# A change to a kernel

A Trainium2 kernel in raw Bass. Each change is traced through the code before it is run; then its result is given, and at the end why.

## The inputs

From the reference program:

~~~python
kernel_name = 'mk_decoder_postln_d1_seqx_r4_f9fe51'
~~~

The reference program's inputs, by name, type and shape:

~~~text
x: float32 [32, 100, 256]
ctx_1024: float32 [32, 361, 256]
mask_1xSxS2_ik1: int32 [1, 100, 361]
L0_attn_W_q: float32 [256, 256]
L0_attn_W_k: float32 [256, 256]
L0_attn_W_v: float32 [256, 256]
L0_attn_W_o: float32 [256, 256]
L0_attn_W_down_kv: float32 [256, 64]
L0_attn_W_up_k: float32 [64, 256]
L0_attn_W_up_v: float32 [64, 256]
L0_xattn_Wq: float32 [64, 256]
L0_xattn_bq: float32 [64]
L0_xattn_Wk: float32 [64, 256]
L0_xattn_bk: float32 [64]
L0_xattn_Wv: float32 [64, 256]
L0_xattn_bv: float32 [64]
L0_xattn_Wo: float32 [256, 64]
L0_xattn_bo: float32 [256]
L0_ffn_Wg: float32 [256, 16]
L0_ffn_bg: float32 [16]
L0_ffn_W1: float32 [16, 256, 1024]
L0_ffn_b1: float32 [16, 1024]
L0_ffn_W2: float32 [16, 1024, 256]
L0_ffn_b2: float32 [16, 256]
~~~

## The kernel

This version passes the check below. Parts that the changes do not touch are left out, as marked.

~~~python
from contextlib import ExitStack
import numpy as np
import concourse.bass as bass
from concourse import mybir
F32 = mybir.dt.float32
F32R = mybir.dt.float32r
I32 = mybir.dt.int32
U32 = mybir.dt.uint32
ALU = mybir.AluOpType
ACT = mybir.ActivationFunctionType
AX_X = mybir.AxisListType.X
P = 128
B, S, D = 32, 100, 256
DC = D // P
H, HD = 16, 16
HQ = 4
HP = P // HD
Q = H // HQ
STRIP = P // HQ
DL = 64
M = 361
MT = [(0, 128), (128, 128), (256, 105)]
DK = 64
E, HID = 16, 1024
HC = HID // P
T = B * S
CAP = -(-T // E)
HALF = CAP // 2
ROW = 260
GATE, TOK = D, D + 1
FAR = 1.0e6
MASKED = -1.0e30
EPS = 1e-5
LOOP0, LOOP1 = 4, 14
STEPS = 20
C_ID, C_DEC, C_TRI, C_HM, C_REV, C_TOK = 0, 128, 228, 328, 336, 368
C_ALL = 400
def constants():
    c = np.zeros((P, C_ALL), np.float32)
    i = np.arange(S)
    c[:, C_ID:C_ID + P] = np.eye(P)
    t = i.astype(np.float32)
    c[:S, C_DEC:C_DEC + S] = np.exp(np.float32(-0.01) * np.abs(t[:, None] - t[None, :])) / np.float32(16.0)
    c[:S, C_TRI:C_TRI + S] = i[:, None] <= i[None, :]
    c[:, C_HM:C_HM + HP] = np.arange(P)[:, None] // HD == np.arange(HP)[None, :]
    c[:, C_REV:C_REV + 2 * E] = np.tile(E - np.arange(E), 2)[None, :]
    c[:S, C_TOK:C_TOK + B] = i[:, None] + S * np.arange(B)[None, :]
    return c
def decoder_kernel(nc, a, out):
    ctx = ExitStack()
    with ctx:
        def sb(name, shape, dt=F32):
            return ctx.enter_context(nc.sbuf_tensor(name, shape, dt))
        def sem(name):
            return ctx.enter_context(nc.semaphore(name))
        bank = [ctx.enter_context(nc.psum_tensor(f"bank{i}", [P, 512], F32)) for i in range(8)]
# ... lines 57 to 81 left out
        bg = sb("bg", [S, E])
        mski = sb("mski", [S, M], I32)
        msk = sb("msk", [S, M])
        empty = sb("empty", [P, ROW])
        xT = sb("xT", [P, DC, 2 * S])
# ... lines 87 to 119 left out
        st2, mv2, ve2, rs2 = sb("st2", [S, 6]), sb("mv2", [S, 2]), sb("ve2", [S, 1]), sb("rs2", [S, 2])
        x2 = sb("x2", [S, 2, D])
        x2T = sb("x2T", [P, DC, S])
        lg = sb("lg", [S, 2, E])
        st3, mv3, ve3, rs3 = sb("st3", [S, 6]), sb("mv3", [S, 2]), sb("ve3", [S, 1]), sb("rs3", [S, 2])
        x3 = sb("x3", [S, 2, D])
        row = sb("row", [S, 2, ROW])
        lmax = sb("lmax", [S, 2])
# ... lines 128 to 155 left out
        slots = nc.dram_tensor("slots", [E * CAP, ROW], F32, kind="Internal").ap()
        l_w0, l_w, l_late, l_xT = sem("l_w0"), sem("l_w"), sem("l_late"), sem("l_xT")
        l_xN = [sem(f"l_xN{i}") for i in range(2)]
        l_cT = [sem(f"l_cT{i}") for i in range(2)]
# ... lines 160 to 167 left out
        s_bT, s_h, s_y = map(sem, "s_bT s_h s_y".split())
        e_q, e_v, e_exp, e_PT, e_x1T, e_qh, e_kv, e_vh, e_BT, e_B, e_o, e_x2T, e_le, e_row, e_x1, e_x2, e_x3 = map(
            sem, "e_q e_v e_exp e_PT e_x1T e_qh e_kv e_vh e_BT e_B e_o e_x2T e_le e_row e_x1 e_x2 e_x3".split())
        e_bT, e_h, e_hh, e_w2 = map(sem, "e_bT e_h e_hh e_w2".split())
        d_msk, d_wc, d_lat, d_max, d_rec, d_aT, d_z1, d_st1, d_mv1 = map(
            sem, "d_msk d_wc d_lat d_max d_rec d_aT d_z1 d_st1 d_mv1".split())
        d_B, d_nm, d_rv, d_z2, d_st2, d_mv2, d_lg, d_st3, d_mv3 = map(
            sem, "d_B d_nm d_rv d_z2 d_st2 d_mv2 d_lg d_st3 d_mv3".split())
        d_lmax, d_ld, d_key, d_kmax, d_oh, d_pose, d_pos, d_base, d_slot, d_seen, d_den, d_row = map(
            sem, "d_lmax d_ld d_key d_kmax d_oh d_pose d_pos d_base d_slot d_seen d_den d_row".split())
        d_hl, d_w2 = sem("d_hl"), sem("d_w2")
        d_zero, d_kh, d_kl, d_ql = map(sem, "d_zero d_kh d_kl d_ql".split())
        l_k = [sem(f"l_k{i}") for i in range(2)]
        d_h, d_yb, d_zf, d_stf, d_mvf, d_tok = map(sem, "d_h d_yb d_zf d_stf d_mvf d_tok".split())
        p_sub, p_zero, p_row0, p_set, p_ve1, p_rs1, p_sh1, p_ve2, p_rs2, p_sh2, p_ve3, p_rs3, p_sh3 = map(
            sem, "p_sub p_zero p_row0 p_set p_ve1 p_rs1 p_sh1 p_ve2 p_rs2 p_sh2 p_ve3 p_rs3 p_sh3".split())
        p_vef, p_rsf, p_yo = map(sem, "p_vef p_rsf p_yo".split())
        o_empty = sem("o_empty")
        o_x3 = [sem(f"o_x3{i}") for i in range(2)]
        o_row = [sem(f"o_row{i}") for i in range(2)]
        o_yo = [[sem(f"o_yo{i}{j}") for j in range(2)] for i in range(2)]
        class Step:
            def __init__(self, u, s):
                self.u, self.s = u, s
                self.peeled = isinstance(u, int)
            def live(self, k):
                return not self.peeled or 0 <= 2 * self.u + self.s - k < B
            def at(self, per, k, j):
                return self.u * (2 * per) + (per * (self.s - k) + j)
            def half_at(self, k):
                return self.u * 16 + (((self.s - k) // 2) + 1) * 16
            def par(self, k):
                return (self.s - k) % 2
            def pair_live(self, k):
                return not self.peeled or 0 <= self.u - k < B // 2
            def pair(self, k, per=1, j=1):
                return self.u * per + (j - k * per)
            def batch(self, k):
                return self.u * 2 + (self.s - k)
        def experts(eng, expert):
            for r in range(2):
                expert(0, r, r == 1, False, False)
            with eng.Fori(1, E // 2 - 1) as v:
                for r in range(2):
                    expert(v, r, True, True, False)
            for r in range(2):
                expert(E // 2 - 1, r, True, True, r == 1)
        def turns(eng, step):
            for u in range(LOOP0):
                for s in range(2):
                    step(Step(u, s))
            with eng.Fori(LOOP0, LOOP1) as u:
                for s in range(2):
                    step(Step(u, s))
            for u in range(LOOP1, STEPS):
                for s in range(2):
                    step(Step(u, s))
        N_W = 3
        N_LATE = 13
        N_SET = 11
        def waits(eng, *pairs):
            values = [v if isinstance(v, int) else eng.to_reg(v) for _, v in pairs]
            eng.wait_ge(l_w, 16 * N_W)
            for (s_, _), v in zip(pairs, values):
                eng.wait_ge(s_, v)
        block = ctx.enter_context(nc.Block())
        @block.sync
        def _(sp):
# ... lines 236 to 238 left out
            def load_xT(t0):
                sp.dma_start(xT[:, :, :], xT_v[:, :, bass.ds(t0, 2 * S)]).then_inc(l_xT, 16)
            def load_xN(b, i):
                sp.dma_start(xN[:, i, :], a["x"][bass.ds(b, 1), :, :].rearrange("o s d -> (o s) d")).then_inc(l_xN[i], 16)
            def load_cT(b, i):
                sp.dma_start(cT[:, i, :, :], ctx_v[:, :, bass.ds(b, 1), :].rearrange("p c o m -> p c (o m)")).then_inc(l_cT[i], 16)
            def load_w1(e, r):
                sp.dma_start(w1[:, r, :, :], a["w1"][bass.ds(e, 1), :, :].rearrange("o (c p) h -> p (o c) h", p=P)).then_inc(l_w1[r], 16)
            def load_w2(e, r):
                sp.dma_start(w2[:, r, :, :], a["w2"][bass.ds(e, 1), :, :].rearrange("o (c p) h -> p (o c) h", p=P)).then_inc(l_w2[r], 16)
            def load_b1(e, r):
                sp.dma_start(b1[:, r, :], a["b1"][bass.ds(e, 1), :, :].rearrange("o p j -> p (o j)")).then_inc(l_w1[r], 16)
            def load_b2(e, r):
                sp.dma_start(b2[:, r, :], a["b2"][bass.ds(e, 1), :].broadcast_to([HALF, D])).then_inc(l_bz[r], 16)
            def load_bx(e, r):
                sp.dma_start(bx[:, r, :, :], slots[bass.ds(e * CAP, CAP), :].rearrange("(i p) c -> p i c", p=HALF)).then_inc(l_bx[r], 16)
            def load_bz(e, r):
                sp.dma_start(bz[:, r, :, :], slots[bass.ds(e * CAP, CAP), :].rearrange("(i p) c -> p i c", p=HALF)).then_inc(l_bz[r], 16)
            def lay_out_keys(st, k):
                waits(sp, (d_kl, st.at(1, k, 1)), *[(s_S, st.at(Q, k + 2, Q))] * st.live(k + 2))
                for h in range(HP):
                    rows = slice(h * HD, (h + 1) * HD)
                    sp.dma_start(kM[rows, st.par(k), :, :, h, :].bitcast(F32), khl[rows, :, :, :].bitcast(F32)).then_inc(l_k[h // HQ], 16)
            n, sem_w = [0], [l_w]
            def w(dst, src):
                sp.dma_start(dst, src).then_inc(sem_w[0], 16)
                n[0] += 1
            for tile, name in ((wd, "wd"), (wkT, "wkT"), (wvT, "wvT")):
                sp.dma_start(tile[:, :, :], a[name].rearrange("(c p) n -> p c n", p=P)).then_inc(l_w0, 16)
            load_xT(0)
            w(cst[:, :], a["cst"])
            w(wq[:, :, :], a["wq"].rearrange("(c p) n -> p c n", p=P))
            w(wuk[:, :], a["wuk"])
            assert n[0] == N_W, n[0]
            sem_w[0] = l_late
            w(wuv[:, :], a["wuv"])
            w(mski[:, :], a["mask"])
            load_xN(0, 0)
            load_xN(1, 1)
            w(wo[:, :, :], a["wo"].rearrange("(c p) n -> p c n", p=P))
            w(xwq[:, :, :], a["xwqT"].rearrange("(c p) n -> p c n", p=P))
            w(xwkv[:, :, 0:DK], a["xwkT"].rearrange("(c p) n -> p c n", p=P))
            w(xwkv[:, :, DK:2 * DK], a["xwvT"].rearrange("(c p) n -> p c n", p=P))
            w(xbq[:, :], a["xbq"])
            w(xbkv[0:DK, :], a["xbk"])
            w(xbkv[DK:2 * DK, :], a["xbv"])
            w(xwo[0:DK, :], a["xwoT"])
            w(xwo[DK:DK + 1, :], a["xbo"])
            w(wg[:, :, :], a["wg"].rearrange("(c p) n -> p c n", p=P))
            w(bg[:, :], a["bg"].broadcast_to([S, E]))
            load_cT(0, 0)
            load_cT(1, 1)
            sp.wait_ge(d_zero, 1)
            lay_out_keys(Step(0, 0), 0)
            sp.wait_ge(s_q, 1)
            load_xT(2 * S)
            assert n[0] == N_W + N_LATE, n[0]
            def step(st):
                s = st.s
                if st.live(7):
                    sp.wait_ge(e_x3, st.at(1, 7, 1))
                    sp.dma_start(out_v[bass.ds(st.batch(7) * S, S), :], x3[:, st.par(7), :]).then_inc(o_x3[st.par(7)], 16)
                if st.live(3) and st.live(1):
                    sp.wait_ge(s_kv, st.at(1, 3, 1))
                    load_cT(st.batch(1), st.par(1))
                if st.live(2) and st.live(0):
                    sp.wait_ge(d_z1, st.at(1, 2, 1))
                    load_xN(st.batch(0), s)
                if st.live(-1):
                    if st.peeled and st.u == 0 and s == 0:
                        sp.wait_ge(p_zero, 1)
                    lay_out_keys(st, -1)
                if st.peeled and st.u == 1 and s == 0:
                    sp.wait_ge(p_set, N_SET)
                    sp.dma_start(slots.rearrange("(n p) c -> p n c", p=P),
                                 empty[:, :].rearrange("p (o c) -> p o c", o=1).broadcast_to([P, E * CAP // P, ROW])).then_inc(o_empty, 16)
                if st.peeled and st.u in (2, 3) and s == 0:
                    r = st.u - 2
                    load_w1(r, r)
                    load_b1(r, r)
                    load_w2(r, r)
                    load_b2(r, r)
                if s == 1 and st.pair_live(-2):
                    sp.wait_ge(s_q, st.pair(-1))
                    load_xT(st.batch(-3) * S)
# ... lines 324 to 329 left out
            def residual_rows(v, r):
                waits(sp, (d_zf, v * 4 + 2 * r), (d_tok, v * 2 + r))
                load_b2(v * 2 + (r + 1), 1 - r)
                load_bz(v * 2 + (r + 1), 1 - r)
            def follow(v, r, later):
                n1 = v * 2 + (r + 1)
                waits(sp, (s_bT, n1))
                load_bx(v * 2 + (2 + r), r)
                if later:
                    residual_rows(v, r)
                waits(sp, (s_h, v * 8 + (4 * r + 4)), (e_h, v * 4 + (2 * r + 2)), (d_h, v * 4 + (2 * r + 2)))
                load_w1(v * 2 + (2 + r), r)
                load_b1(v * 2 + (2 + r), r)
                waits(sp, (d_w2, n1))
                load_w2(v * 2 + (2 + r), r)
# ... lines 345 to 350 left out
            for r in range(2):
                for i in range(2):
                    sp.wait_ge(o_yo[r][i], 16 * (E // 2))
                sp.wait_ge(o_x3[r], 16 * (B // 2))
        @block.tensor
        def _(pe):
            mm = pe.matmul
            def wait_latest(*users):
                for there, s_, value in users:
                    if there:
                        pe.wait_ge(s_, value)
                        return
            pe.wait_ge(l_w0, 16 * 3)
            for c in range(DC):
                for w_, first in ((wkT, True), (wvT, False)):
                    for k in range(DC):
                        last = mm(M0[:, c * DL:(c + 1) * DL], w_[:, k, c * P:(c + 1) * P], wd[:, k, :],
                                  start=first and k == 0, stop=not first and k == DC - 1)
            last.then_inc(s_wc, 1)
            pe.wait_ge(d_wc, 1)
            pe.wait_ge(p_set, N_SET)
            def project_latent(p):
                pe.wait_ge(l_xT, p * 16)
                for c in range(DC):
                    i = mm(M1[0:DL, 0:2 * S], wc[:, c, :], xT[:, c, :], start=c == 0, stop=c == DC - 1)
                i.then_inc(s_lat, 1)
            def project_q():
                for o in range(DC):
                    for c in range(DC):
                        i = mm(M2[:, o * 2 * S:(o + 1) * 2 * S], wq[:, c, o * P:(o + 1) * P], xT[:, c, :],
                               start=c == 0, stop=c == DC - 1)
                i.then_inc(s_q, 1)
            def project_k(half_):
                for o in range(DC):
                    i = mm(M0[:, o * S:(o + 1) * S], wuk[:, o * P:(o + 1) * P], latT[:, half_ * S:(half_ + 1) * S],
                           start=True, stop=True)
                i.then_inc(s_k, 1)
            def context_values(st, *bank_free):
                waits(pe, *bank_free)
                for m, (m0, mn) in enumerate(MT):
                    i = pe.transpose(M1[0:mn, m * DK:(m + 1) * DK], kvT[DK:2 * DK, m0:m0 + mn],
                                     ident[DK:2 * DK, DK:2 * DK])
                i.then_inc(s_vh, 1)
            project_latent(1)
            pe.wait_ge(l_w, 16 * N_W)
            project_q()
            pe.wait_ge(d_lat, 1)
            project_k(0)
            pe.wait_ge(l_late, 16 * N_LATE)
            def project_v(half_, bank_):
                mm(bank_[0:S, 0:D], latT[:, half_ * S:(half_ + 1) * S], wuv[:, :], start=True, stop=True).then_inc(s_v, 1)
            def project_cross(st, k):
                pe.wait_ge(e_o, st.at(1, k, 1))
                mm(M1[0:S, 0:D], oT[:, :], xwo[:, :], start=True, stop=True).then_inc(s_wo2, 1)
            def cross_scores(st):
                pe.wait_ge(e_qh, st.at(1, 4, 1))
                mm(M0[0:S, 0:M], qhT[:, :], kvT[0:DK, :], start=True, stop=True).then_inc(s_B, 1)
            def slot0(st):
                s = st.s
                if st.live(3):
                    pe.wait_ge(l_cT[st.par(3)], st.half_at(3))
                    wait_latest((st.live(5), d_z2, st.at(1, 5, 1)),
                                (s == 0 and st.live(4), e_vh, st.at(1, 4, 1)), (s == 0 and st.pair_live(0), d_lat, st.pair(0)),
                                (st.live(1), e_v, st.at(1, 1, 1)))
                    for c in range(DC):
                        i = mm(M1[:, 0:M], xwkv[:, c, :], cT[:, st.par(3), c, :], start=c == 0, stop=c == DC - 1)
                    i.then_inc(s_kv, 1)
            def slot1(st):
                s = st.s
                if st.live(2):
                    pe.wait_ge(d_aT, st.at(1, 2, 1))
                    wait_latest((st.live(4), d_B, st.at(1, 4, 1)), (st.live(0), d_kl, st.at(1, 0, 1)), (st.live(3), d_z1, st.at(1, 3, 1)))
                    for c in range(DC):
                        i = mm(M0[0:S, 0:D], aT[:, c, :], wo[:, c, :], start=c == 0, stop=c == DC - 1)
                    i.then_inc(s_wo, 1)
                if st.live(6):
                    pe.wait_ge(e_x2, st.at(1, 6, 1))
# ... lines 428 to 430 left out
                    for c in range(DC):
                        i = pe.transpose(M2[:, c * S:(c + 1) * S], x2[:, st.par(6), c * P:(c + 1) * P], ident[0:S, 0:S])
                    i.then_inc(s_x2T, 1)
                if st.live(3):
# ... lines 435 to 438 left out
                    for c in range(DC):
                        i = pe.transpose(M1[:, c * S:(c + 1) * S], x1[:, st.par(3), c * P:(c + 1) * P], ident[0:S, 0:S])
                    i.then_inc(s_x1T, 1)
            def slot2(st):
# ... lines 443 to 451 left out
                    mm(places, ones[0:S, 0:S],
                       seen[:, :].rearrange("p (o e) -> p o e", o=1).broadcast_to([S, 2, E]), start=False, stop=False)
                    mm(M2[0:S, 2 * E:3 * E], ones[0:S, 0:S], oh[:, 0, :], start=False, stop=True).then_inc(s_cum, 1)
                if st.live(6):
                    pe.wait_ge(e_x2T, st.at(1, 6, 1))
                    for c in range(DC):
                        i = mm(M2[0:S, 0:E], x2T[:, c, :], wg[:, c, :], start=c == 0, stop=c == DC - 1)
                    i.then_inc(s_lg, 1)
                if st.live(3):
                    pe.wait_ge(e_x1T, st.at(1, 3, 1))
                    if st.live(-1):
                        pe.wait_ge(d_kl, st.at(1, -1, 1))
                    wait_latest((st.live(2), d_z1, st.at(1, 2, 1)), (True, d_B, st.at(1, 4, 1)))
                    for c in range(DC):
                        i = mm(M0[0:DK, 0:S], xwq[:, c, :], x1T[:, c, :], start=c == 0, stop=c == DC - 1)
                    i.then_inc(s_qh, 1)
            def next_latents(st):
                wait_latest((st.live(3), e_kv, st.at(1, 3, 1)), (st.live(1), e_v, st.at(1, 1, 1)))
                project_latent(st.pair(-1))
            def next_keys(st):
                if st.s == 1:
                    pe.wait_ge(d_lat, st.pair(-1))
                wait_latest((st.live(2), d_z1, st.at(1, 2, 1)), (st.live(4), d_B, st.at(1, 4, 1)),
                            (True, d_kl, st.at(1, 0, 1)))
                project_k(1 - st.s)
            def slot3_early(st):
                s = st.s
                if s == 0 and st.live(0):
                    wait_latest((st.live(3), e_vh, st.at(1, 3, 1)), (True, d_lat, st.pair(0)))
                    project_v(0, M1)
            def slot3(st):
                s = st.s
                if st.live(4):
                    pe.wait_ge(e_B, st.at(1, 4, 1))
                    wait_latest((s == 0 and st.pair_live(4), d_pose, st.pair(4)), (st.live(6), d_lg, st.at(1, 6, 1)),
                                (s == 1 and st.live(0), e_v, st.at(1, 0, 1)), (s == 0 and st.pair_live(0), d_ql, st.pair(0)),
                                (st.live(5), e_BT, st.at(1, 5, 1)))
                    for m, (m0, mn) in enumerate(MT):
                        i = pe.transpose(M2[0:mn, m * S:(m + 1) * S], pB[:, m0:m0 + mn], ident[0:S, 0:S])
                    i.then_inc(s_BT, 1)
            def ends(st):
                s = st.s
                if st.live(4):
                    pe.wait_ge(e_BT, st.at(1, 4, 1))
                if st.live(4):
                    wait_latest((s == 0 and st.live(0), e_v, st.at(1, 0, 1)),
                                (st.live(3), e_vh, st.at(1, 3, 1)), (s == 0 and st.live(5), d_z2, st.at(1, 5, 1)),
                                (st.live(5), e_o, st.at(1, 5, 1)))
                    for m, (m0, mn) in enumerate(MT):
                        i = mm(M1[0:DK + 1, 0:S], vh[0:mn, st.par(4), m, :], pBT[0:mn, m, :], start=m == 0, stop=m == 2)
                    i.then_inc(s_o, 1)
                if s == 1 and st.pair_live(-1):
                    if not st.live(4):
                        pe.wait_ge(e_v, st.at(1, 0, 1))
                    project_q()
                if s == 1 and st.live(4):
                    project_cross(st, 4)
                if s == 0 and st.live(-1):
                    if not st.live(4):
                        pe.wait_ge(d_ql, st.pair(0))
                    project_v(1, M2)
            def step(st):
                s = st.s
                for g, others in enumerate((slot0, slot1, slot2, slot3)):
                    if st.live(1):
                        pe.wait_ge(e_exp, st.at(Q, 1, g + 1))
                        if g >= 2 or st.live(2):
                            pe.wait_ge(e_PT, st.at(Q, 1, g - 1))
                        for j in range(HQ):
                            i = pe.transpose(psT[g % 2][0:S, j * S:(j + 1) * S], pr[:, g * HQ + j, :], ident[0:S, 0:S])
                        i.then_inc(s_PT, 1)
                    if g == 0 and s == 0 and st.live(4):
                        cross_scores(st)
                    if g == 0 and s == 1 and st.live(5):
                        project_cross(st, 5)
                    if g == 1 and s == 1 and st.pair_live(-1):
                        next_latents(st)
                    if g == 2 and st.live(-1):
                        next_keys(st)
                    if g == 3:
                        slot3_early(st)
                    if st.live(0):
                        if g == 0:
                            if s == 0:
                                pe.wait_ge(d_ql, st.pair(0))
                        if g < 2:
                            pe.wait_ge(l_k[g], st.at(16 * HQ, 0, 16 * HQ))
                        if g >= 2 or st.live(1):
                            pe.wait_ge(d_max, st.at(Q, 0, g - 1))
                        c, h0 = g // 2, HQ * (g % 2)
                        for q_, k_, first, end in ((qh, 0, True, False), (ql, 0, False, False), (qh, 1, False, True)):
                            i = mm(psS[g % 2][0:S, 0:HQ * S], q_[:, c, s * S:(s + 1) * S], kM[:, s, c, k_, h0:h0 + HQ, :],
                                   start=first, stop=end)
                        i.then_inc(s_S, 1)
                    if g == 0 and s == 1 and st.live(4):
                        cross_scores(st)
                    others(st)
                    if st.live(1):
                        pe.wait_ge(e_PT, st.at(Q, 1, g + 1))
                        if g == 0:
                            pe.wait_ge(e_v, st.at(1, 1, 1))
                            if st.live(2):
                                pe.wait_ge(d_aT, st.at(1, 2, 1))
                        for k in range(2):
                            for j in range(HQ):
                                rows = slice(j * STRIP, (j + 1) * STRIP)
                                cols = slice((k * DC + g // 2) * S, (k * DC + g // 2 + 1) * S)
                                of = vS[:, st.par(1), g * HQ + j, :] if k == 0 else onesS[:, g % 2, :]
                                i = mm(psO[rows, cols], of, pT[:, g % 2, j, :], start=g == k == 0, stop=g == Q - 1 and k == 1,
                                       tile_position=(0, j * STRIP))
                        i.then_inc(s_PV, 1)
                ends(st)
# ... lines 564 to 566 left out
            def rows_in(r, loaded):
                pe.wait_ge(l_bx[r], loaded)
                for c in range(DC):
                    for i in range(2):
                        k = c * 2 + i
                        ins = pe.transpose(psX[:, k * HALF:(k + 1) * HALF], bx[:, r, i, c * P:(c + 1) * P], ident[0:HALF, 0:HALF])
                ins.then_inc(s_bT, 1)
            rows_in(0, 16)
            def expert(v, r, old1, old2, last):
# ... lines 576 to 578 left out
                for q in range(HC // 2):
# ... lines 580 to 585 left out
                    i.then_inc(s_h, 1)
                if not last:
                    rows_in(1 - r, v * 16 + (16 if r == 0 else 32))
                if old1:
                    second_layer(v, r)
            def second_layer(v, r):
# ... lines 592 to 595 left out
                pe.wait_ge(d_w2, n)
                if not isinstance(v, int) or v * 2 + r > 2:
                    pe.wait_ge(d_yb, v * 2 + (r - 2))
                k = 1 - r
                for i in range(2):
                    rows = slice(i * HALF, (i + 1) * HALF)
                    for j in range(HC):
                        for h_, w_, first, end in ((hh, w2h, True, False), (hh, w2l, False, False), (hl, w2h, False, True)):
                            ins = mm(psY[k][0:HALF, i * D:(i + 1) * D], h_[:, k, j, rows], w_[:, k, j, :],
                                     start=j == 0 and first, stop=j == HC - 1 and end)
                ins.then_inc(s_y, 1)
            experts(pe, expert)
            second_layer(E // 2, 0)
        @block.scalar
        def _(act):
            def copy(dst, src):
                return act.activation(dst, src, ACT.Copy)
            def put_q(p):
                act.wait_ge(s_q, p)
                copy(qh[:, :, :].rearrange("p c t -> p (c t)"), M2[:, 0:DC * 2 * S]).then_inc(e_q, 1)
            def put_v(st, k, bank_):
                act.wait_ge(s_v, st.at(1, k, 1))
                for o in range(2):
                    i = copy(vS[:, st.par(k), :, :].rearrange("p (c o j) w -> p c o j w", c=DC, o=2)[:, :, o, :, o * HD:(o + 1) * HD],
                             bank_[0:S, 0:D].rearrange("p (c o j d) -> p c o j d", c=DC, o=2, j=HQ)[:, :, o, :, :])
                i.then_inc(e_v, 1)
            def normalise(dst, z, rs, s_sh, s_x, value, *free):
                waits(act, (s_sh, value), *free)
                act.activation(dst, z, ACT.Identity, bias=rs[:, 1:2], scale=rs[:, 0:1]).then_inc(s_x, 1)
            def put_context_values(st):
                act.wait_ge(s_vh, st.at(1, 3, 1))
                copy(vh[:, st.par(3), 0:2, 0:DK], M1[:, 0:2 * DK].rearrange("p (m d) -> p m d", m=2))
                copy(vh[0:MT[2][1], st.par(3), 2, 0:DK], M1[0:MT[2][1], 2 * DK:3 * DK]).then_inc(e_vh, 1)
            def probabilities(st, k, g):
                act.wait_ge(p_sub, st.at(Q, k, g + 1))
                if st.live(k + 1):
                    act.wait_ge(s_PT, st.at(Q, k + 1, g + 1))
                act.activation(pr[:, g * HQ:(g + 1) * HQ, :], sc[:, g * HQ:(g + 1) * HQ, :], ACT.Exp).then_inc(e_exp, 1)
            put_q(1)
            def step(st):
                s = st.s
                for g in range(Q):
                    if st.live(1):
                        act.wait_ge(s_PT, st.at(Q, 1, g + 1))
                        if g >= 2 or st.live(2):
                            act.wait_ge(s_PV, st.at(Q, 1, g - 1))
                        copy(pT[:, g % 2, :, :].rearrange("p h q -> p (h q)"), psT[g % 2][0:S, 0:HQ * S]).then_inc(e_PT, 1)
                    if g == 0:
                        if st.live(3):
                            act.wait_ge(s_kv, st.at(1, 3, 1))
                            if st.live(4):
                                act.wait_ge(s_B, st.at(1, 4, 1))
                            act.activation(kvT[:, :], M1[:, 0:M], ACT.Identity, bias=xbkv[:, :]).then_inc(e_kv, 1)
                        if st.live(3):
                            normalise(x1[:, st.par(3), :], z1[:, :], rs1, p_sh1, e_x1, st.at(1, 3, 1), *[(d_z2, st.at(1, 5, 1))] * st.live(5))
                        if st.live(1):
                            probabilities(st, 1, Q - 1)
                        if st.live(7):
                            normalise(x3[:, st.par(7), :], x2[:, st.par(7), :], rs3, p_sh3, e_x3, st.at(1, 7, 1),
                                      *[(o_x3[st.par(7)], st.half_at(9))] * st.live(9))
                    if g == 1:
                        if s == 0 and st.pair_live(4):
                            act.wait_ge(d_ld, st.pair(4))
                            act.activation(le[:, :, :], ld[:, :, :], ACT.Exp).then_inc(e_le, 1)
                        if st.live(6):
                            act.wait_ge(s_x2T, st.at(1, 6, 1))
                            copy(x2T[:, :, :].rearrange("p c q -> p (c q)"), M2[:, 0:DC * S]).then_inc(e_x2T, 1)
                        if st.live(3):
                            act.wait_ge(s_x1T, st.at(1, 3, 1))
                            copy(x1T[:, :, :].rearrange("p c q -> p (c q)"), M1[:, 0:DC * S]).then_inc(e_x1T, 1)
                        if st.live(4):
                            act.wait_ge(d_nm, st.at(1, 4, 1))
                            if st.live(5):
                                act.wait_ge(s_BT, st.at(1, 5, 1))
                            act.activation(pB[:, :], sB[:, :], ACT.Exp, bias=nmB[:, :], scale=0.125,
                                           accum_out=rsB[:, st.par(4):st.par(4) + 1]).then_inc(e_B, 1)
                        if st.live(7):
                            if st.live(9):
                                act.wait_ge(o_row[st.par(7)], st.half_at(9))
                            copy(row[:, st.par(7), 0:D], x2[:, st.par(7), :]).then_inc(e_row, 1)
                    if g == 2:
                        if st.live(3):
                            put_context_values(st)
                            act.wait_ge(s_qh, st.at(1, 3, 1))
                            act.activation(qhT[:, :], M0[0:DK, 0:S], ACT.Identity, bias=xbq[:, :]).then_inc(e_qh, 1)
                    if g == 3:
                        if s == 0 and st.live(0):
                            put_v(st, 0, M1)
                        if st.live(4):
                            act.wait_ge(s_BT, st.at(1, 4, 1))
                            copy(pBT[:, 0:2, :].rearrange("p m q -> p (m q)"), M2[:, 0:2 * S])
                            copy(pBT[0:MT[2][1], 2, :], M2[0:MT[2][1], 2 * S:3 * S]).then_inc(e_BT, 1)
                    if g == 1 and st.live(5):
                        normalise(x2[:, st.par(5), :], z2[:, :], rs2, p_sh2, e_x2, st.at(1, 5, 1),
                                  *[(e_row, st.at(1, 7, 1)), (e_x3, st.at(1, 7, 1))] * st.live(7))
                    if g >= 1 and st.live(0):
                        probabilities(st, 0, g - 1)
                if st.live(4):
                    act.wait_ge(s_o, st.at(1, 4, 1))
                    copy(oT[:, :], M1[0:DK + 1, 0:S]).then_inc(e_o, 1)
                if s == 0 and st.live(-1):
                    if st.live(1):
                        act.wait_ge(s_PV, st.at(Q, 1, Q))
                    put_v(st, -1, M2)
                if s == 1 and st.pair_live(-1):
                    put_q(st.pair(-1))
            turns(act, step)
            def rows_in(n, r):
                act.wait_ge(s_bT, n)
                copy(bxT[:, r, :, :].rearrange("p c t -> p (c t)"), psX[:, 0:DC * CAP]).then_inc(e_bT, 1)
            rows_in(1, 0)
            def expert(v, r, old1, old2, last):
                act.wait_ge(l_w1[r], v * 32 + 32)
                if old2:
                    act.wait_ge(s_y, v * 2 + (r - 1))
                for q in (0, 2):
                    act.wait_ge(s_h, v * 8 + (4 * r + q + 1))
                    if old1:
                        act.wait_ge(d_hl, v * 8 + (4 * r + q - 3))
                    for j in (2 * q, 2 * q + 1):
                        i = act.activation(hT[:, j, :], psH[q][:, (j % 2) * CAP:(j % 2 + 1) * CAP], ACT.Relu,
                                           bias=b1[:, r, j:j + 1])
                    i.then_inc(e_h, 1)
                    act.wait_ge(e_h, v * 4 + (2 * r + q // 2 + 1))
                    copy(hh[:, r, 2 * q:2 * q + 2, :], hT[:, 2 * q:2 * q + 2, :]).then_inc(e_hh, 1)
                    act.wait_ge(d_h, v * 4 + (2 * r + q // 2 + 1))
                    copy(hh[:, r, 2 * q + 2:2 * q + 4, :], hT[:, 2 * q + 2:2 * q + 4, :]).then_inc(e_hh, 1)
                if not last:
                    rows_in(v * 2 + (r + 2), 1 - r)
                act.wait_ge(l_w2[r], v * 16 + 16)
                copy(w2h[:, r, :, :], w2[:, r, :, :]).then_inc(e_w2, 1)
            experts(act, expert)
        @block.vector
        def _(dve):
            def normal_stats(z, stats, moments, s_z, n_z, s_st, s_mv, value):
                dve.wait_ge(s_z, n_z)
                dve.bn_stats(stats, z).then_inc(s_st, 1)
                waits(dve, (s_st, value))
                dve.bn_aggr(moments, stats).then_inc(s_mv, 1)
            dve.memset(kM[:, 0, :, :, :, :].bitcast(F32), 0.0).then_inc(d_zero, 1)
            dve.wait_ge(s_wc, 1)
            dve.tensor_copy(wc[:, :, :].rearrange("p c l -> p (c l)"), M0[:, 0:DC * DL]).then_inc(d_wc, 1)
            def put_latent(p):
                dve.wait_ge(s_lat, p)
                dve.tensor_copy(latT[:, :], M1[0:DL, 0:2 * S]).then_inc(d_lat, 1)
            def put_low_queries(p):
                dve.wait_ge(e_q, p)
                dve.tensor_tensor(ql[:, :, :].rearrange("p c t -> p (c t)"), M2[:, 0:DC * 2 * S],
                                  qh[:, :, :].rearrange("p c t -> p (c t)").bitcast(F32), ALU.subtract).then_inc(d_ql, 1)
            def put_keys(n):
                dve.wait_ge(s_k, n)
                if not isinstance(n, int) or n > 1:
                    for l_ in l_k:
                        dve.wait_ge(l_, n * (16 * HQ) - 16 * HQ)
                keys = M0[:, 0:DC * S].rearrange("p (c t) -> p c t", c=DC)
                dve.tensor_copy(kh, keys).then_inc(d_kh, 1)
                dve.wait_ge(d_kh, n)
                dve.tensor_tensor(kl, keys, kh.bitcast(F32), ALU.subtract).then_inc(d_kl, 1)
            def masked_scores(st):
                waits(dve, (s_B, st.at(1, 4, 1)), *[(e_B, st.at(1, 5, 1))] * st.live(5))
                dve.tensor_tensor_reduce(sB[:, :], M0[0:S, 0:M], msk[:, :], 1.0, -3.0e38, ALU.add, ALU.max,
                                         mxB[:, :]).then_inc(d_B, 1)
                dve.wait_ge(d_B, st.at(1, 4, 1))
                dve.tensor_scalar(nmB[:, :], mxB[:, :], -0.125, None, ALU.mult).then_inc(d_nm, 1)
            def second_residual(st, k):
                dve.wait_ge(e_B, st.at(1, k, 1))
                dve.reciprocal(rvB[:, :], rsB[:, st.par(k):st.par(k) + 1]).then_inc(d_rv, 1)
                dve.wait_ge(d_rv, st.at(1, k, 1))
                dve.wait_ge(s_wo2, st.at(1, k, 1))
                if st.live(k + 1):
                    dve.wait_ge(e_x2, st.at(1, k + 1, 1))
                dve.scalar_tensor_tensor(out=z2[:, :], in0=M1[0:S, 0:D], scalar=rvB[:, :], in1=x1[:, st.par(k), :],
                                         op0=ALU.mult, op1=ALU.add).then_inc(d_z2, 1)
            def second_stats(st, k):
                normal_stats(z2[:, :], st2[:, :], mv2[:, :], d_z2, st.at(1, k, 1), d_st2, d_mv2, st.at(1, k, 1))
            put_latent(1)
            dve.wait_ge(l_w, 16 * N_W)
            put_low_queries(1)
            put_keys(1)
            dve.wait_ge(l_late, 16 * N_LATE)
            dve.tensor_scalar(msk[:, :], mski[:, :], 0.0, MASKED, ALU.is_equal, ALU.mult).then_inc(d_msk, 1)
            def step(st):
                s = st.s
                if s == 0 and st.live(4):
                    masked_scores(st)
                for g in range(Q):
                    if g == 1 and s == 1 and st.pair_live(-1):
                        dve.wait_ge(s_v, st.at(1, 0, 1))
                        put_latent(st.pair(-1))
                    if st.live(0):
                        waits(dve, (s_S, st.at(Q, 0, g + 1)), *[(e_exp, st.at(Q, 1, g + 1))] * st.live(1))
                        for j in range(HQ):
                            h = g * HQ + j
                            i = dve.tensor_tensor_reduce(sc[:, h, :], psS[g % 2][0:S, j * S:(j + 1) * S], dec, 1.0, -3.0e38,
                                                         ALU.mult, ALU.max, mx[:, h:h + 1])
                        i.then_inc(d_max, 1)
                    if g == 0 and s == 1 and st.live(4):
                        masked_scores(st)
                    if g == 1 and not st.live(2) and st.live(-1):
                        put_keys(st.at(1, -1, 1))
                    if g == 1 and st.live(2):
                        dve.wait_ge(s_wo, st.at(1, 2, 1))
                        dve.wait_ge(l_xN[st.par(2)], st.half_at(2))
                        if st.live(3):
                            dve.wait_ge(e_x1, st.at(1, 3, 1))
                        dve.tensor_tensor(z1[:, :], M0[0:S, 0:D], xN[:, st.par(2), :], ALU.add).then_inc(d_z1, 1)
                        normal_stats(z1[:, :], st1[:, :], mv1[:, :], d_z1, st.at(1, 2, 1), d_st1, d_mv1, st.at(1, 2, 1))
                        if st.live(-1):
                            put_keys(st.at(1, -1, 1))
                    if g == 2 and st.live(6):
                        dve.wait_ge(s_lg, st.at(1, 6, 1))
                        dve.tensor_tensor(lg[:, s, :], M2[0:S, 0:E], bg[:, :], ALU.add).then_inc(d_lg, 1)
                        if st.live(7):
                            dve.wait_ge(p_sh3, st.at(1, 7, 1))
                        normal_stats(x2[:, s, :], st3[:, :], mv3[:, :], e_x2, st.at(1, 6, 1), d_st3, d_mv3, st.at(1, 6, 1))
                    if g == 2 and s == 0 and st.pair_live(4):
                        dve.wait_ge(s_cum, st.pair(4))
                        dve.tensor_tensor(pose[:, :, :], M2[0:S, E:3 * E].rearrange("p (s e) -> p s e", s=2), oh[:, :, :],
                                          ALU.mult).then_inc(d_pose, 1)
                        dve.tensor_tensor(seen[:, :], seen[:, :], oh[:, 0, :], ALU.add).then_inc(d_seen, 1)
                        dve.wait_ge(d_seen, st.pair(4, 2, 1))
                        dve.tensor_tensor(seen[:, :], seen[:, :], oh[:, 1, :], ALU.add).then_inc(d_seen, 1)
                        dve.wait_ge(d_pose, st.pair(4))
                        dve.tensor_reduce(pos[:, :], pose[:, :, :], AX_X, ALU.add).then_inc(d_pos, 1)
                        dve.wait_ge(d_pos, st.pair(4))
                        dve.tensor_scalar(over[:, :], pos[:, :], float(CAP), FAR, ALU.is_gt, ALU.mult)
                        dve.scalar_tensor_tensor(out=base[:, :], in0=kmax[:, :], scalar=-float(CAP), in1=pos[:, :],
                                                 op0=ALU.mult, op1=ALU.add).then_inc(d_base, 1)
                        dve.wait_ge(d_base, st.pair(4))
                        if st.pair_live(5):
                            for i in range(2):
                                dve.wait_ge(o_row[i], (st.pair(5)) * 16)
                        dve.scalar_tensor_tensor(out=slot[:, :], in0=base[:, :], scalar=float(E * CAP - 1), in1=over[:, :],
                                                 op0=ALU.add, op1=ALU.add).then_inc(d_slot, 1)
                        dve.wait_ge(e_le, st.pair(4))
                        dve.tensor_reduce(den[:, :], le[:, :, :], AX_X, ALU.add).then_inc(d_den, 1)
                        dve.wait_ge(d_den, st.pair(4))
                        dve.wait_ge(e_row, st.pair(4, 2, 2))
                        dve.reciprocal(row[:, :, GATE:GATE + 1], den[:, :].rearrange("p (s o) -> p s o", o=1)).then_inc(d_row, 1)
                        dve.tensor_copy(row[:, :, TOK:TOK + 1],
                                        tok[:, bass.ds(st.batch(8), 2)].rearrange("p (s o) -> p s o", o=1)).then_inc(d_row, 1)
                if s == 0 and st.live(4):
                    second_residual(st, 4)
                if st.live(1):
                    dve.wait_ge(s_PV, st.at(Q, 1, Q))
                    dve.reciprocal(rec[:, :], psO[:, DC * S:2 * DC * S]).then_inc(d_rec, 1)
                    dve.wait_ge(d_rec, st.at(1, 1, 1))
                    if st.live(2):
                        dve.wait_ge(s_wo, st.at(1, 2, 1))
                    dve.tensor_tensor(aT[:, :, :].rearrange("p c q -> p (c q)"), psO[:, 0:DC * S], rec[:, :],
                                      ALU.mult).then_inc(d_aT, 1)
                if s == 1 and st.pair_live(-1):
                    put_low_queries(st.pair(-1))
                if s == 1 and st.live(4):
                    second_residual(st, 4)
                if st.live(4):
                    second_stats(st, 4)
                if s == 1 and st.pair_live(3):
                    dve.wait_ge(d_lg, st.pair(3, 2, 2))
                    dve.tensor_reduce(lmax[:, :], lg[:, :, :], AX_X, ALU.max).then_inc(d_lmax, 1)
                    dve.wait_ge(d_lmax, st.pair(3))
                    dve.tensor_tensor(ld[:, :, :], lg[:, :, :],
                                      lmax[:, :].rearrange("p (s o) -> p s o", o=1).broadcast_to([S, 2, E]),
                                      ALU.subtract).then_inc(d_ld, 1)
                    dve.wait_ge(d_ld, st.pair(3))
                    dve.scalar_tensor_tensor(out=key[:, :, :], in0=ld[:, :, :], scalar=0.0, in1=rev,
                                             op0=ALU.is_ge, op1=ALU.mult).then_inc(d_key, 1)
                    dve.wait_ge(d_key, st.pair(3))
                    dve.tensor_reduce(kmax[:, :], key[:, :, :], AX_X, ALU.max).then_inc(d_kmax, 1)
                    dve.wait_ge(d_kmax, st.pair(3))
                    dve.tensor_tensor(oh[:, :, :], rev,
                                      kmax[:, :].rearrange("p (s o) -> p s o", o=1).broadcast_to([S, 2, E]),
                                      ALU.is_equal).then_inc(d_oh, 1)
            turns(dve, step)
            def expert(v, r, old1, old2, last):
# ... lines 871 to 890 left out
            def finish(v, r, more):
# ... lines 892 to 906 left out
                for i in range(2):
                    dve.scalar_tensor_tensor(out=zf[:, i, :], in0=yb[:, i, :], scalar=bz[:, k, i, GATE:GATE + 1],
                                             in1=bz[:, k, i, 0:D], op0=ALU.mult, op1=ALU.add).then_inc(d_zf, 1)
                for i in range(2):
                    dve.wait_ge(d_zf, v * 4 + (2 * r - 1 + i))
# ... lines 912 to 918 left out
        def _(pool):
# ... lines 920 to 934 left out
            def scale_and_shift(mv, ve, rs, s_mv, s_ve, s_rs, s_sh, value, used):
                pool.wait_ge(s_mv, value)
                pool.tensor_tensor(ve[:, :], mv[:, 1:2], epst[0:S, 0:1], ALU.add).then_inc(s_ve, 1)
                pool.wait_ge(s_ve, value)
                if used is not None:
                    pool.wait_ge(used, value - 1)
                pool.tensor_tensor(rs[:, 0:1], ve[:, :], half[0:S, 0:1], ALU.pow).then_inc(s_rs, 1)
                waits(pool, (s_rs, value))
                pool.tensor_scalar(rs[:, 1:2], mv[:, 0:1], rs[:, 0:1], -1.0, ALU.mult, ALU.mult).then_inc(s_sh, 1)
            def dispatch(st):
                waits(pool, (d_row, st.pair(4, 2, 2)), (d_slot, st.pair(4)), (o_empty, 16), (p_row0, 1))
                pool.indirect_dma_start(slots, bass.IndirectOffsetOnAxis(ap=slot[:, st.s:st.s + 1].bitcast(U32), axis=0),
                                        row[:, st.s, :], None, bounds_check=E * CAP - 1,
                                        oob_is_err=False).then_inc(o_row[st.s], 16)
            def step(st):
                s = st.s
                for g in range(Q):
                    if g == 1 and s == 1 and st.pair_live(4):
                        dispatch(st)
                    if st.live(0):
                        pool.wait_ge(d_max, st.at(Q, 0, g + 1))
                        quad = sc[:, g * HQ:(g + 1) * HQ, :]
                        pool.tensor_tensor(quad, quad,
                                           mx[:, g * HQ:(g + 1) * HQ].rearrange("p (h o) -> p h o", o=1).broadcast_to([S, HQ, S]),
                                           ALU.subtract).then_inc(p_sub, 1)
                    if g == 0 and st.live(5):
                        scale_and_shift(mv2, ve2, rs2, d_mv2, p_ve2, p_rs2, p_sh2, st.at(1, 5, 1), e_x2 if st.live(6) else None)
                    if g == 3 and st.live(2):
                        scale_and_shift(mv1, ve1, rs1, d_mv1, p_ve1, p_rs1, p_sh1, st.at(1, 2, 1), e_x1 if st.live(3) else None)
                if st.live(6):
                    scale_and_shift(mv3, ve3, rs3, d_mv3, p_ve3, p_rs3, p_sh3, st.at(1, 6, 1), e_x3 if st.live(7) else None)
                if s == 0 and st.pair_live(4):
                    dispatch(st)
            turns(pool, step)
            out_v = out.rearrange("b s d -> (b s) d")
            for i in range(2):
                pool.wait_ge(o_x3[i], 16 * (B // 2))
            def expert(v, r, old1, old2, last):
                m = v * 4 + 2 * r
# ... lines 974 to 979 left out
                for i in range(2):
                    waits(pool, (p_rsf, n), *[(o_yo[r][i], v * 16)] * old2)
                    pool.tensor_scalar(yo[:, r, i, :], zf[:, i, :], mvf[:, i, 0:1], rsf[:, i:i + 1],
                                       ALU.subtract, ALU.mult).then_inc(p_yo, 1)
                pool.wait_ge(d_tok, n)
                for i in range(2):
# ... lines 986 to 1004 left out
def kernel(**inputs):
    import concourse.bacc as bacc
    from concourse.bass_utils import run_bass_kernel_spmd
    arrays = layout(**{k: np.asarray(v) for k, v in inputs.items()})
    nc = bacc.Bacc("TRN2", target_bir_lowering=False, num_devices=1)
    aps = {k: nc.dram_tensor(f"in_{k}", v.shape, mybir.dt.from_np(v.dtype), kind="ExternalInput").ap()
           for k, v in arrays.items()}
    out = nc.dram_tensor("out_0", (B, S, D), F32, kind="ExternalOutput").ap()
    decoder_kernel(nc, aps, out)
    r = run_bass_kernel_spmd(nc, [{f"in_{k}": v for k, v in arrays.items()}], core_ids=[0])
    return r.results[0]["out_0"]
~~~

## The check

Each version is built for the chip and then run in the instruction-level simulator with its race detector on. The run must end, and the outputs must be finite and agree with the reference within bounds. A version can fail by a data race, a semaphore race, a deadlock, NaN or inf, wrong values, a read of memory that it has not written, or a refusal by the build. The simulator fills memory that was never written with NaN and refuses most reads of bytes that still belong to an earlier tile.

## Change 1, to the kernel above

~~~diff
--- before.py
+++ after.py
@@ -269,6 +269,8 @@
             w(cst[:, :], a["cst"])
             w(wq[:, :, :], a["wq"].rearrange("(c p) n -> p c n", p=P))
             w(wuk[:, :], a["wuk"])
+            sp.wait_ge(d_zero, 1)
+            lay_out_keys(Step(0, 0), 0)
             assert n[0] == N_W, n[0]
             sem_w[0] = l_late
             w(wuv[:, :], a["wuv"])
@@ -288,8 +290,6 @@
             w(bg[:, :], a["bg"].broadcast_to([S, E]))
             load_cT(0, 0)
             load_cT(1, 1)
-            sp.wait_ge(d_zero, 1)
-            lay_out_keys(Step(0, 0), 0)
             sp.wait_ge(s_q, 1)
             load_xT(2 * S)
             assert n[0] == N_W + N_LATE, n[0]
@@ -396,7 +396,6 @@
             project_q()
             pe.wait_ge(d_lat, 1)
             project_k(0)
-            pe.wait_ge(l_late, 16 * N_LATE)
             def project_v(half_, bank_):
                 mm(bank_[0:S, 0:D], latT[:, half_ * S:(half_ + 1) * S], wuv[:, :], start=True, stop=True).then_inc(s_v, 1)
             def project_cross(st, k):
@@ -477,6 +476,8 @@
             def slot3_early(st):
                 s = st.s
                 if s == 0 and st.live(0):
+                    if st.peeled and st.u == 0:
+                        pe.wait_ge(l_late, 16 * N_LATE)
                     wait_latest((st.live(3), e_vh, st.at(1, 3, 1)), (True, d_lat, st.pair(0)))
                     project_v(0, M1)
             def slot3(st):
@@ -622,6 +623,10 @@
             def normalise(dst, z, rs, s_sh, s_x, value, *free):
                 waits(act, (s_sh, value), *free)
                 act.activation(dst, z, ACT.Identity, bias=rs[:, 1:2], scale=rs[:, 0:1]).then_inc(s_x, 1)
+            def normalise_unrouted(st):
+                if st.live(7):
+                    normalise(x3[:, st.par(7), :], x2[:, st.par(7), :], rs3, p_sh3, e_x3, st.at(1, 7, 1),
+                              *[(o_x3[st.par(7)], st.half_at(9))] * st.live(9))
             def put_context_values(st):
                 act.wait_ge(s_vh, st.at(1, 3, 1))
                 copy(vh[:, st.par(3), 0:2, 0:DK], M1[:, 0:2 * DK].rearrange("p (m d) -> p m d", m=2))
@@ -650,9 +655,8 @@
                             normalise(x1[:, st.par(3), :], z1[:, :], rs1, p_sh1, e_x1, st.at(1, 3, 1), *[(d_z2, st.at(1, 5, 1))] * st.live(5))
                         if st.live(1):
                             probabilities(st, 1, Q - 1)
-                        if st.live(7):
-                            normalise(x3[:, st.par(7), :], x2[:, st.par(7), :], rs3, p_sh3, e_x3, st.at(1, 7, 1),
-                                      *[(o_x3[st.par(7)], st.half_at(9))] * st.live(9))
+                        if st.live(0):
+                            normalise_unrouted(st)
                     if g == 1:
                         if s == 0 and st.pair_live(4):
                             act.wait_ge(d_ld, st.pair(4))
@@ -699,6 +703,8 @@
                     put_v(st, -1, M2)
                 if s == 1 and st.pair_live(-1):
                     put_q(st.pair(-1))
+                if not st.live(0):
+                    normalise_unrouted(st)
             turns(act, step)
             def rows_in(n, r):
                 act.wait_ge(s_bT, n)
@@ -772,8 +778,9 @@
             dve.wait_ge(l_w, 16 * N_W)
             put_low_queries(1)
             put_keys(1)
-            dve.wait_ge(l_late, 16 * N_LATE)
-            dve.tensor_scalar(msk[:, :], mski[:, :], 0.0, MASKED, ALU.is_equal, ALU.mult).then_inc(d_msk, 1)
+            def put_mask():
+                dve.wait_ge(l_late, 16 * N_LATE)
+                dve.tensor_scalar(msk[:, :], mski[:, :], 0.0, MASKED, ALU.is_equal, ALU.mult).then_inc(d_msk, 1)
             def step(st):
                 s = st.s
                 if s == 0 and st.live(4):
@@ -834,6 +841,8 @@
                         dve.reciprocal(row[:, :, GATE:GATE + 1], den[:, :].rearrange("p (s o) -> p s o", o=1)).then_inc(d_row, 1)
                         dve.tensor_copy(row[:, :, TOK:TOK + 1],
                                         tok[:, bass.ds(st.batch(8), 2)].rearrange("p (s o) -> p s o", o=1)).then_inc(d_row, 1)
+                if st.peeled and st.u == 0 and s == 0:
+                    put_mask()
                 if s == 0 and st.live(4):
                     second_residual(st, 4)
                 if st.live(1):
~~~

### Trace

1. The diff, hunk by hunk.
   - Sync prologue: `sp.wait_ge(d_zero, 1)` and `lay_out_keys(Step(0, 0), 0)` move ahead of the 13 `l_late` loads. They touch kM half 0, khl, `l_k`, `d_kl` and `l_w`.
   - The same two lines leave their place before `sp.wait_ge(s_q, 1)`.
   - Tensor prologue: `pe.wait_ge(l_late, 16 * N_LATE)` is removed.
   - `slot3_early`: that wait reappears for u = 0, s = 0, before `project_v(0, M1)`.
   - Scalar: new helper `normalise_unrouted(st)`, with the same x3 normalisation (x2, rs3, `p_sh3`, `e_x3`, `o_x3`).
   - Scalar g == 0: the x3 normalisation is issued there only if `st.live(0)`.
   - Scalar step end: it is issued there if `not st.live(0)`.
   - Vector prologue: the `l_late` wait and the msk write are wrapped in `put_mask()`.
   - Vector step: `put_mask()` is called after the g loop of step u = 0, s = 0.

2. Sync queue, moved key layout. For Step(0, 0), k = 0, the wait is `d_kl` >= at(1, 0, 1) = 0 + 0 + 1 = 1. The `s_S` pair is dropped, because live(2) tests 0 <= -2, which is false. `waits` also takes `l_w` >= 48, and the three `w` loads are issued before it. Can `d_kl` reach 1 while the 13 late loads are still unissued? `d_kl` comes from `put_keys(1)`, which waits `s_k` >= 1 from `project_k(0)`. That needs `d_lat` 1, `l_xT` 16, `l_w` 48, `l_w0` 48, `d_wc` and `p_set` 11. `put_low_queries(1)` comes earlier on Vector and needs `e_q` 1, which comes from `put_q(1)` after `s_q` 1. None of these printed waits names `l_late`. The Pool lines that raise `p_set` are left out, so whether they wait on a late load cannot be read here. The visible chain closes.

3. Contents of kM at that moment. The memset of kM half 0 raises `d_zero`, and Sync still waits for it. khl is complete at `d_kl` 1. The eight DMAs (HP = 8) split four to `l_k[0]` and four to `l_k[1]`, giving 64 each. This matches at(64, 0, 64) = 64 on Tensor. Moving them earlier leaves the counts unchanged.

4. The removed Tensor wait: which late tiles does Tensor read before `slot3_early` of step 0? In step 0 only live(0) and the negative ages hold. The work is `next_keys` at g = 2 (wuk, in `l_w`), and scores from qh, ql and kM. wuv is first read in `project_v(0, M1)`, directly after the new wait at 16 * 13 = 208. wo is first read at step 2, xwkv at step 3 and wg at step 6, all later on the queue. Sync issues its late loads once the layout is queued. Its next waits are `s_q` 1, already met, and then step waits, so 208 is reachable.

5. The Vector move: could `put_mask` after the g loop of step 0 block Tensor? In that loop Vector serves `s_S` 1 to 4 and `put_keys(2)` at g = 1. The latter waits `s_k` 2, which Tensor raises in `next_keys` at g = 2. Tensor there waits `d_kl` 1, and `psS` scores at g = 2 need `d_max` at(4, 0, 1) = 1. That is already issued at g = 0, so no cycle forms. `put_mask` then waits only on DMAs. `masked_scores` first reads msk at step 4. Between the two, Vector waits on its own later increments, such as `d_rec` in step 1 and `d_z1` in step 2. The tiles bg and xN are read at steps 6 and 2, after the wait.

6. Scalar in a prologue step and in the loop. Step number n = 2u + s. live(7) first holds at n = 7, in the peeled range u = 3, s = 1. live(0) is also true there, so the x3 normalisation stays at g == 0. For u in 4 to 13 `peeled` is false, so `live` is true for every k and the position is again g == 0. Middle trip u = 10, s = 0: `e_x3` is raised to 20 - 7 + 1 = 14 at g == 0. The x2 normalisation at g == 1 waits `e_x3` >= 14, already issued above it. That trip is sound.

7. Scalar in the drain. For u = 14 and 15, n = 28 to 31, live(0) tests n < 32 and holds. At n = 31, `e_x3` becomes 31 - 7 + 1 = 25. At u = 16, s = 0, n = 32, live(0) fails, so the x3 normalisation of batch 25 moves to the end of the step. Does anything inside that step need it? At g == 1:
   `if g == 1 and st.live(5): normalise(x2[:, st.par(5), :], ... *[(e_row, st.at(1, 7, 1)), (e_x3, st.at(1, 7, 1))] * st.live(7))`.
   live(5): 27 < 32, true. live(7): 25 < 32, true. The value of at(1, 7, 1) is 16 * 2 + (0 - 7 + 1) = 26. The wait is therefore `e_x3` >= 26.

8. Who could raise `e_x3` to 26? The only printed increment is the x3 call, through `normalise`, on Scalar itself. Normalisations for n = 7 to 31 give exactly 25. The 26th stands after `put_q`, at the foot of the very step in which Scalar is waiting at g == 1. Scalar executes its stream in order, and the Trainium skill's ScalarE queue is strict FIFO; a wait that stands ahead of the producing instruction on one queue never lets it be reached. No other queue can supply the count: Sync only waits on `e_x3` at(1, 7, 1), and Pool only waits on it. The `e_row` term does not stall, since the row copy precedes it in the same g == 1. Scalar stops forever at n = 32, independent of timing.

9. Spread of the stall. Sync at n = 32 waits `e_x3` 26 to store x3. Tensor at n = 33 waits `e_x2` at(1, 6, 1) = 33 - 6 + 1 = 28 in `slot1`, which is the x2 normalisation that is stuck. The final waits for `o_x3` at 256 never complete.

10. Other places before n = 32. Until then the x3 normalisation is unmoved, and `o_x3` at half_at(9) keeps its values. x3 and x2 accesses keep their order. The prologue moves showed no unordered access in the printed lines. The expert and second-layer code lies after the stall, so its missing lines do not matter.

11. Weighing. The unseen `p_set` lines are the only open point in the prologue, and a fault there would most naturally also be a stall. The certain fault on every schedule is the self-wait of Scalar at step 32, which asks for 26 where 25 exist. The forecast is a deadlock.

Verdict before the run: it deadlocks (chance of passing: 2 in 100).

### Result

The version deadlocked.

~~~text
DeadlockException: Deadlock detected!
simulate(): machine quiescent with 39 timeline(s) still parked — deadlock:
  Core 0: ACT waits for an instruction of its own.
  The program has branches, so an instruction said to be still to come may never run.
  Core 0: ACT is stuck at I-3837 (A
~~~

## Trying a fix

Steps 7 and 8 found it: "ACT waits for an instruction of its own" is the `e_x3` wait for 26 at step 32; I-3837, its line cut at "(A", is likely that wait. The x3 normalisation must precede x2's whenever `live(5)` holds, so both guards need that age.

~~~diff
--- before.py
+++ after.py
@@ -656,5 +656,5 @@
                         if st.live(1):
                             probabilities(st, 1, Q - 1)
-                        if st.live(0):
+                        if st.live(5):
                             normalise_unrouted(st)
                     if g == 1:
@@ -704,5 +704,5 @@
                 if s == 1 and st.pair_live(-1):
                     put_q(st.pair(-1))
-                if not st.live(0):
+                if not st.live(5):
                     normalise_unrouted(st)
             turns(act, step)
~~~

Steps 7 to 36 now raise `e_x3` at g == 0, before x2 is overwritten; only steps 37 and 38 defer it, and they have no x2 normalisation. Pool's step 37 wait for 31 is met at Scalar's step end, which needs `p_sh3` 31 from Pool's step 36. Row copies and dispatches do not need the deferred call. A race in the moved prologue or left-out lines remains a small risk. Chance of passing: 93 in 100.

The patched version passed the check.

The pass confirms the cause and the repair in the simulator; the patched version was not run on a chip. The patch cures the fault but gives up the deferral in steps 32 to 36. "both guards need that age" is too strong: a g == 1 call ahead of the x2 normalisation would do. "dispatches do not need the deferred call" holds only of the dispatches' own waits: Pool reaches those of steps 38 and 39 only behind its step 37 wait.

## Why change 1 failed

The deciding rule is one of queue order: a queue that waits in order cannot reach a later producer of its own. In the original kernel the x3 call stood in g == 0 under `if st.live(7):`, ahead of the x2 normalisation in every step that had both, which protected the wait. The Trainium skill's page on debugging hangs names unsatisfiable semaphore waits as a cause, so a chip would hang too (not run).

The trace in hindsight. The forecast was right, and steps 7 and 8 decided it. Step 9 is false in "Tensor at n = 33 waits `e_x2` at(1, 6, 1) = 33 - 6 + 1 = 28". Tensor does not get there: in step 32, group 2, it waits at the latest for `e_PT` >= st.at(Q, 1, 3) = 16 * 8 - 4 + 3 = 127, which Scalar raises only at g == 2, behind its stuck wait. The conclusion is untouched. The doubt in step 2, the unseen lines that raise `p_set`, is settled by the patched version, which keeps the moved key layout and passes.

To carry over. When an instruction is moved later within its own engine's step, list the waits on its semaphore that stand on that same engine between the old and the new place. Then evaluate them in the steps where the moved branch applies, which here are the drain steps.
